# A change to a kernel

A Trainium2 kernel in raw Bass. Each change is traced through the code before it is run; then its result is given, and at the end why.

## The inputs

The reference program's inputs, by name, type and shape:

~~~text
L0_attn_x: float32 [1, 2048, 128]
L0_attn_Wq: float32 [128, 128]
L0_attn_Wk: float32 [128, 128]
L0_attn_Wv: float32 [128, 128]
L0_attn_Wo: float32 [128, 128]
L0_ffn_router_w: float32 [8, 128]
L0_ffn_gate_w: float32 [8, 352, 128]
L0_ffn_up_w: float32 [8, 352, 128]
L0_ffn_down_w: float32 [8, 128, 352]
L1_attn_w_qkv: float32 [128, 3072]
L1_attn_w_conv: float32 [16, 1, 13, 1]
L1_attn_w_fc: float32 [1024, 128]
L1_attn_b_fc: float32 [128]
L1_ffn_gate_w: float32 [8, 128]
L1_ffn_wg: float32 [8, 64, 128]
L1_ffn_wu: float32 [8, 64, 128]
L1_ffn_wd: float32 [8, 128, 64]
L1_ffn_sg: float32 [64, 128]
L1_ffn_su: float32 [64, 128]
L1_ffn_sd: float32 [128, 64]
~~~

## The kernel

This version passes the check below. Parts that the changes do not touch are left out, as marked.

~~~python
from contextlib import ExitStack
import concourse.bass as bass
from concourse import mybir
ALU = mybir.AluOpType
ACT = mybir.ActivationFunctionType
AX = mybir.AxisListType.X
F32 = mybir.dt.float32
BF16 = mybir.dt.bfloat16
I32 = mybir.dt.int32
NT = 16
NS = 32
NTS = 23
NSTRIP = 64
NW = 18
# ... lines 15 to 24 left out
        self.engine, self.sems, self.passed = engine, sems, {}
    def wait_ge(self, name, value):
        if value > self.passed.get(name, 0):
            self.engine.wait_ge(self.sems[name], value)
            self.passed[name] = value
def e3(v):
    return v.rearrange("p (c e) -> p c e", e=8)
def c3(v):
    return v.rearrange("p (c n) -> p c n", n=32)
def heads32(v):
    return v.rearrange("p (h n) -> p h n", n=32)
def over(v, n):
    return v.unsqueeze(2).to_broadcast([v.shape[0], v.shape[1], n])
class Memory:
    def __init__(self, nc, ctx):
        def sb(name, words, parts=128, dt=F32):
            return ctx.enter_context(nc.sbuf_tensor(name, [parts, words], dt))
# ... lines 42 to 47 stand in the diff
        X = self.X = sb("X", 16 * 139)
        XN = self.XN = sb("XN", 2048)
        XNT = self.XNT = sb("XNT", 2048)
        RA = self.RA = sb("RA", 16384)
        RB = self.RB = sb("RB", 8192)
        RC = self.RC = sb("RC", NS * 8 * 18 + 16)
        RD = self.RD = sb("RD", 4096)
        RE = self.RE = sb("RE", 4096)
        RP = self.RP = sb("RP", 6144)
        con = sb("con", 308)
        self.ident, self.sel, self.hmask = con[:, 0:128], con[:, 128:144], con[:, 144:148]
        self.ones4, self.centre = con[:, 148:180], con[:, 180:308]
        self.con = con
        self.wqk = sb("wqk", 256)
        self.wv = sb("wv", 128)
        self.wo = sb("wo", 136)
        self.won = sb("won", 128)
# ... lines 65 to 83 left out
        self.Xv, self.LGS = self.XL[:, :, 3:131], self.XL[:, :, 131:139]
        self.XNv = XN[:, :].rearrange("p (c d) -> p c d", d=128)
        self.XNTv = XNT[:, :].rearrange("p (c d) -> p c d", d=128)
        self.var = self.mv[:, :].rearrange("p (c two) -> p c two", two=2)
        self.KB = RA[:, 0:8192].rearrange("p (s h k) -> p s h k", h=4, k=32)
        self.VB = RA[:, 8192:16384].rearrange("p (s g f) -> p s g f", g=4, f=32)
# ... lines 90 to 103 left out
        self.CUM, self.cut = RC[:, 4424:4440].bitcast(BF16), RC[:, 4440:4448]
        self.GU = RA[:, 0:5632].rearrange("p (e n) -> p e n", e=8)
        self.DW = RB[:, 0:3072].rearrange("p (e k n) -> p e k n", e=8, k=3)
        self.WV = RB[:, 7168:8192]
        self.MM = [RA[:, 11264 + 2048 * k:13312 + 2048 * k].rearrange("p (j c d) -> p j c d", j=4, c=4)
# ... lines 109 to 113 left out
        self.W3 = RD[:, 0:1160]
        self.D3 = RD[:, 1160:1800].rearrange("p (k n) -> p k n", k=5)
        F = RP
        self.tc, self.PD, self.EB, self.TQ = F[0:1, 0:128], F[0:1, 128:136], F[0:1, 136:144], F[0:1, 144:152]
        self.tm = F[0:1, 152:216]
        self.ev8, self.evq = F[0:1, 216:216 + 8 * NTS], F[0:1, 400:400 + 8 * NTS]
        self.ends, self.went = F[0:1, 584:584 + NTS], F[0:1, 608:608 + NTS]
        self.XS = F[:, 1008:2056].rearrange("p (t d) -> p t d", d=131)
        self.XT = [F[:, 2056 + 128 * k:2184 + 128 * k] for k in range(2)]
        self.SG = [F[:, 2312 + 384 * k:2312 + 384 * k + 352] for k in range(2)]
        self.H = [F[:, 3080 + 384 * k:3464 + 384 * k] for k in range(2)]
        self.HT = [F[:, 3848 + 384 * k:4232 + 384 * k] for k in range(2)]
        self.Y = [F[:, 4616 + 130 * k:4746 + 130 * k] for k in range(4)]
        self.ID = F[:, 5136:5136 + NTS].bitcast(I32)
        self.IDF = F[:, 5160:5164]
        self.XH = [F[:, 5168 + 128 * k:5296 + 128 * k] for k in range(2)]
        self.XB = RP[:, 4096 + 1536:4096 + 1568]
        self.D1 = [RA[:, k:k + 512] for k in (8192, 8704, 9216, 15360)]
        self.AT = [RA[:, k:k + 512] for k in (9728, 10240, 10752, 15872)]
        self.CT = RA[:, 0:8192].rearrange("p (c n) -> p c n", c=4)
        self.E3 = [RP[:, 2048 * k:2048 * k + 2048] for k in range(2)]
        self.E3T = [RE[:, 2048 * k:2048 * k + 2048].rearrange("p (c n) -> p c n", c=16) for k in range(2)]
        self.A, self.B = RD[:, 1800:2312], RD[:, 2312:2824]
        self.BT = [RD[:, 2824 + 512 * k:3336 + 512 * k] for k in range(2)]
        F = RP[:, 4096:6144]
        self.a_, self.aT = F[:, 0:128], F[:, 128:256]
        self.ZZ = [F[:, 256:512], F[:, 512:768]]
        self.AZ, self.T1, self.T2, self.T3 = (F[:, 768 + 128 * k:896 + 128 * k] for k in range(4))
        self.AV = F[:, 1280:1536]
        self.sc2 = F[:, 1568:1600]
        self.AXT = sm[:, 0:512]
        self.ZT = sm[0:64, 512:1024]
        self.e2 = F[:, 1600:1728]
        self.G = RP[:, 0:512]
        self.ones_row = self.cst[0:1, 32:160]
        self.eye = self.cst[:, 160:192].unsqueeze(1).to_broadcast([128, 4, 32])
        self.sums3, self.rec3, self.nm3 = self.sc2[:, 27:31], sm[:, 1024:1028], sm[:, 1028:1032]
# ... lines 151 to 159 stand in the diff
        return self.P[b % 3][:, 480 * g + a:480 * g + a + n]
    def cells(self, b, h, n):
        return self.P[b % 3][:, 960 * h:960 * h + 960].rearrange("p (k z) -> p k z", k=2)[:, :, 0:n]
def keep_busy(e, m, n):
    for _ in range(n):
        e.matmul(m.PS[6][:, 0:256], m.ident, m.con[:, 0:256], start=True, stop=True)
NB = 22
SERVED = {0: 1, 5: 2, 9: 3}
def strips_of(b):
    return range(3 * b, min(3 * b + 3, NSTRIP))
def last_strip(k):
    return min(8 * k + 11, NSTRIP - 1)
def ends_in(k):
    return last_strip(k) // 3
def outputs_after(b):
    return [k for k in range(8) if min(ends_in(k) + (2 if k < 5 else 1), NB - 1) == b]
ROUTED = [(0, 4), (4, 8), (8, 12), (12, 14), (14, 16)]
RANKED = {2: 0, 4: 1, 6: 2, 7: 3}
def order_of_turns():
    turns = []
    for b in range(NB + 2):
        if b < NB:
            turns.append(("scores", b))
        if b in SERVED:
            turns.append(("serve", SERVED[b]))
# ... lines 185 to 189 left out
PAIRS = [(kind, k, h) for kind, k in TURNS for h in range(2 if kind in ("scores", "serve") else 1)]
def pair_of(kind, k, h=0):
    return 2 * (PAIRS.index((kind, k, h)) % 3)
def wait_pair(w, kind, k, h=0):
    n = PAIRS.index((kind, k, h)) - 3
    if n >= 0:
        kind, k, h = PAIRS[n]
        if kind == "scores":
            w.wait_ge("ad", 2 * k + h + 1)
        elif kind == "output":
# ... lines 200 to 202 left out
        elif kind == "square":
            w.wait_ge("me", 2 * k + 2)
        elif kind == "table":
# ... lines 206 to 233 left out
def attention0_tensor(e, w, S, m):
    PS, ident, XNTv = m.PS, m.ident, m.XNTv
    def turn0(b):
# ... lines 237 to 241 left out
        for k in range(4):
            t = e.transpose(PS[b % 2][:, 128 * k:128 * k + 128], m.XNv[:, 4 * b + k, :], ident)
        t.then_inc(S["tp0"], 1)
    def project(b):
        xt = m.XNT[:, 512 * b:512 * b + 512]
# ... lines 247 to 249 left out
        e.matmul(PS[2], m.wqk[:, 0:128], xt, start=True, stop=True).then_inc(S["mqk"], 1)
        w.wait_ge("qkc", 4 * b)
        e.matmul(PS[3], m.wqk[:, 128:256], xt, start=True, stop=True).then_inc(S["mqk"], 1)
# ... lines 253 to 260 left out
    def values(b):
# ... lines 262 to 264 left out
        for t_ in range(16):
            for h in range(4):
                t = e.matmul(bank[32 * h:32 * h + 32, 32 * t_:32 * t_ + 32],
                             m.XNT[:, 512 * b + 32 * t_:512 * b + 32 * t_ + 32], m.wv[:, 32 * h:32 * h + 32],
                             start=True, stop=True)
        t.then_inc(S["mv"], 1)
    def expand(b):
        for z in range(2):
            bank = finish_banks(m, b)[z]
            w.wait_ge("rnw", 2 * b + z + 1)
            for k in range(4):
                t = e.matmul(bank[:, 128 * k:128 * k + 128], m.RNX[:, 512 * z + 128 * k:512 * z + 128 * k + 128], ident,
# ... lines 277 to 289 left out
    def logits_in(b):
        w.wait_ge("ev0", b + 1)
        w.wait_ge("wre", 1)
        for k in range(4):
            t = e.matmul(PS[b % 2][:, 8 * k:8 * k + 8], XNTv[:, 4 * b + k, :], m.wrc, start=True, stop=True)
# ... lines 295 to 317 left out
    def scores(b):
# ... lines 319 to 324 left out
        for i in range(len(strips_of(b))):
# ... lines 326 to 329 left out
            for g in range(4):
                r = slice(32 * g, 32 * g + 32)
# ... lines 332 to 334 left out
    def pv(s):
# ... lines 336 to 338 left out
        while q < end:
# ... lines 340 to 344 left out
            for half in range(2):
                for g in range(4):
                    at = 256 * half + q % 256
                    t = e.matmul(sum_bank(m, k)[32 * g:32 * g + 32, at:at + stop - q],
# ... lines 349 to 361 left out
    def rank(i, bank):
        a, b = ROUTED[i]
        w.wait_ge("oh", 5 * i + 5)
        w.wait_ge("cps", 2)
        t = e.matmul(bank[:, 0:8 * (b - a)], m.tri[:, 0:128], m.OH[:, 8 * a:8 * b], start=True, stop=True)
        for c in range(a, b - 1):
            t = e.matmul(bank[:, 8 * (c + 1 - a):8 * (b - a)].rearrange("p (c e) -> p c e", e=8), m.tri[:, 128:256],
                         m.OH[:, 8 * c:8 * c + 8].unsqueeze(1).to_broadcast([128, b - c - 1, 8]), start=False, stop=True,
                         skip_group_check=True)
        if i:
            w.wait_ge("cu", 2 * i)
            t = e.matmul(bank[:, 0:8 * (b - a)].rearrange("p (c e) -> p c e", e=8), m.tri[:, 128:256],
                         m.CUM[:, 8 * i - 8:8 * i].unsqueeze(1).to_broadcast([128, b - a, 8]), start=False, stop=True,
                         skip_group_check=True)
        t.then_inc(S["rk"], 1)
    def square(x):
# ... lines 378 to 380 left out
        for c in range(4):
            for i in range(2):
                r, h = slice(64 * i, 64 * i + 64), 2 * c + x % 2
# ... lines 384 to 409 left out
def attention0_vector(e, w, S, m):
    X, PS = m.Xv, m.PS
    def norm0(b):
        f = slice(4 * b, 4 * b + 4)
# ... lines 414 to 420 left out
        e.tensor_scalar(m.sd0[:, f], m.var[:, f, 1], 1e-5, None, ALU.add).then_inc(S["va"], 1)
# ... lines 422 to 427 left out
    def roots(b):
        f = slice(128 * b, 128 * b + 128)
# ... lines 430 to 433 left out
    def normal(b):
        q = slice(128 + 512 * b, 640 + 512 * b)
# ... lines 436 to 443 left out
    def values():
        w.wait_ge("mv", 1)
        w.wait_ge("zvb", 2)
        for h in range(2):
            r = slice(32 * h, 32 * h + 32)
            e.tensor_copy(m.VB[r, 0:16, :, 8 * h:8 * h + 8], finish_banks(m, 0)[2][r, :].rearrange(
                "p (t g d) -> p t g d", g=4, d=8)).then_inc(S["vbv"], 1)
    def logits_in(b):
        f = slice(4 * b, 4 * b + 4)
        w.wait_ge("lxm", b + 1)
        w.wait_ge("sq", b + 1)
        e.tensor_tensor(m.LGS[:, 4 * b:4 * b + 4, :], PS[b % 2][:, 0:32].rearrange("p (c x) -> p c x", x=8), over(m.sd0[:, f], 8),
# ... lines 456 to 458 left out
    e.memset(m.RA[:, 8192:10240], 0.0).then_inc(S["zvb"], 1)
# ... lines 460 to 481 left out
    def biased(b, h):
# ... lines 483 to 487 left out
        at = 512 * pair_of("scores", b, h)
        bank = m.PSA[:, at:at + 1024].rearrange("p (k z) -> p k z", k=2)[:, :, 0:160 * n]
        out = m.cells(b, h, 160 * n)
        bias = m.BIAS[:, 320 * h:320 * h + 320].rearrange("p (k c) -> p k c", k=2)
        e.tensor_tensor(out.rearrange("p k (i c) -> p k i c", i=n), bank.rearrange("p k (i c) -> p k i c", i=n),
                        bias.unsqueeze(2).to_broadcast([128, 2, n, 160]), ALU.add).then_inc(S["ad"], 1)
    def normed(k):
# ... lines 495 to 503 left out
        e.transpose(m.RT, m.RS.rearrange("p (j h) -> p j h", h=4).unsqueeze(3).to_broadcast([128, 8, 4, 8])
# ... lines 505 to 507 left out
    def finished(k):
        w.wait_ge("mwo", k + 1)
        w.wait_ge("lx", 4)
        e.tensor_tensor(m.XL[:, 2 * k:2 * k + 2, 3:139], out_bank(m, k)[:, 0:272].rearrange("p (z d) -> p z d", z=2),
                        m.XL[:, 2 * k:2 * k + 2, 3:139], ALU.add).then_inc(S["x1"], 1)
# ... lines 513 to 519 left out
    def spread(k):
        w.wait_ge("bn1", 4 * k + 4)
        e.tensor_scalar(m.sd[:, 2 * k:2 * k + 2], m.XL[:, 2 * k:2 * k + 2, 2], 1e-5, None, ALU.add).then_inc(S["va"], 1)
    def scaled(k):
        c = slice(2 * k, 2 * k + 2)
# ... lines 525 to 529 left out
    def choose(i):
        a, b = ROUTED[i]
        n = b - a
        val = e3(m.val[:, 0:8 * n])
        w.wait_ge("x1", b // 2)
        w.wait_ge("ldr", 16)
        e.tensor_reduce(m.mx[:, 0:n], m.LGS[:, a:b, :], AX, ALU.max).then_inc(S["oh"], 1)
        w.wait_ge("oh", 5 * i + 1)
        e.tensor_tensor(val, m.LGS[:, a:b, :], over(m.mx[:, 0:n], 8), ALU.is_equal).then_inc(S["oh"], 1)
        w.wait_ge("oh", 5 * i + 2)
        e.tensor_tensor(val, val, w8.unsqueeze(1).to_broadcast([128, n, 8]), ALU.mult).then_inc(S["oh"], 1)
        w.wait_ge("oh", 5 * i + 3)
        e.tensor_reduce(m.m2[:, a:b], val, AX, ALU.max).then_inc(S["oh"], 1)
        w.wait_ge("oh", 5 * i + 4)
        e.tensor_tensor(e3(m.OH[:, 8 * a:8 * b]), w8.unsqueeze(1).to_broadcast([128, n, 8]), over(m.m2[:, a:b], 8),
                        ALU.is_equal).then_inc(S["oh"], 1)
    def count(i):
        a, b = ROUTED[i]
        w.wait_ge("oh", 5 * i + 5)
        e.tensor_reduce(m.cut, m.OH[:, 8 * a:8 * b].rearrange("p (c e) -> p e c", e=8), AX, ALU.add).then_inc(S["cu"], 1)
# ... lines 550 to 552 left out
        else:
            e.tensor_tensor(m.CUM[:, 8 * i:8 * i + 8], m.CUM[:, 8 * i - 8:8 * i], m.cut, ALU.add).then_inc(S["cu"], 1)
    def place(i):
# ... lines 556 to 558 left out
        e.tensor_tensor(e3(m.pl[:, 0:8 * n]), e3(rank_bank(m, i)[:, 0:8 * n]), e3(m.OH[:, 8 * a:8 * b]),
                        ALU.mult).then_inc(S["ps"], 1)
        w.wait_ge("ps", 3 * i + 1)
        e.tensor_reduce(m.mx[:, 4:4 + n], e3(m.pl[:, 0:8 * n]), AX, ALU.add).then_inc(S["ps"], 1)
        w.wait_ge("ps", 3 * i + 2)
        e.scalar_tensor_tensor(m.POS[:, a:b], m.m2[:, a:b], 2048.0, m.mx[:, 4:4 + n], ALU.mult,
                               ALU.add).then_inc(S["ps"], 1)
    for kind, b in TURNS:
        if kind == "scores":
# ... lines 568 to 574 left out
        elif kind == "output":
# ... lines 576 to 581 left out
            if b == 6:
                spread(6)
# ... lines 584 to 591 left out
    spread(7)
# ... lines 593 to 599 left out
def newton_step(e, w, S, m, a, b, k, name, base, after, value):
    x, y, u = m.sd[:, a:b], m.rs[:, a:b], m.nt[:, a:b]
    if k == 0:
        w.wait_ge(after, value)
        e.tensor_scalar(x, m.var[:, a:b, 1], 1e-5, None, ALU.add).then_inc(S[name], 1)
        return
    w.wait_ge(name, base + k)
    if k == 1:
        e.tensor_scalar(y.bitcast(I32), x.bitcast(I32), -0.5, float(0x5f3759df), ALU.mult, ALU.add).then_inc(S[name], 1)
# ... lines 609 to 612 left out
    else:
        e.scalar_tensor_tensor(y, u, 1.5, y, ALU.add, ALU.mult).then_inc(S[name], 1)
def attention0_scalar(e, w, S, m):
    PS = m.PS
    def root(b):
        f = slice(4 * b, 4 * b + 4)
        w.wait_ge("va", b + 1)
        e.activation(m.sd0[:, f], m.sd0[:, f], ACT.Sqrt).then_inc(S["sq"], 1)
    def turned0(b):
        w.wait_ge("tp0", b + 1)
        e.activation(m.XNT[:, 512 * b:512 * b + 512], PS[b % 2], ACT.Copy).then_inc(S["ev0"], 1)
    def projected(b, z):
        f = slice(512 * z, 512 * z + 512)
        w.wait_ge("mqk", 2 * b + z + 1)
        e.activation(m.QK[b][:, f], PS[2 + z], ACT.Copy).then_inc(S["qkc"], 1)
# ... lines 628 to 633 left out
    def values(b, heads):
# ... lines 635 to 637 left out
        for h in heads:
            r = slice(32 * h, 32 * h + 32)
            e.activation(m.VB[r, 16 * b:16 * b + 16, :, 8 * h:8 * h + 8],
                         bank[r, :].rearrange("p (t g d) -> p t g d", g=4, d=8), ACT.Copy).then_inc(S["vba"], 1)
# ... lines 642 to 649 left out
    e.activation(m.wrc, PS[7][:, 0:8], ACT.Copy).then_inc(S["wre"], 1)
    w.wait_ge("wrm", 2)
    e.activation(m.wo[:, 128:136], PS[7][:, 8:16], ACT.Copy).then_inc(S["wre"], 1)
# ... lines 653 to 662 left out
    e.activation(m.KB[:, 0:16, 2, :], m.KN.rearrange("p (t k) -> p t k", k=32), ACT.Copy,
# ... lines 664 to 675 left out
    def out(k):
# ... lines 677 to 679 left out
        e.activation(m.EV[k % 2], sum_bank(m, k), ACT.Copy).then_inc(S["evo"], 1)
    def square(x):
        for i in range(2):
            w.wait_ge("mp2", x + 1)
            e.activation(m.MM[x // 2][:, 2 * (x % 2) + i, :, :], PS[pair_of("square", x) + i].rearrange(
                "p (c d) -> p c d", c=4), ACT.Copy).then_inc(S["me"], 1)
    for kind, b in TURNS:
        if kind == "scores":
# ... lines 688 to 692 left out
        elif kind == "serve":
# ... lines 694 to 696 left out
    def root1(k):
        f = slice(2 * k, 2 * k + 2)
# ... lines 699 to 709 left out
def attention0_gpsimd(e, w, S, m):
    def wide(b):
        w.wait_ge("rn", 2 * b + 2)
        w.wait_ge("rnx", 2 * b)
        for z in range(2):
            a = 128 * b + 64 * z
            e.tensor_copy(m.RNX[:, 512 * z:512 * z + 512].rearrange("p (h d) -> p h d", d=8),
                          over(m.RN[:, a:a + 64], 8)).then_inc(S["rnw"], 1)
# ... lines 718 to 724 left out
    e.memset(m.RA[:, 10240:16384], 0.0).then_inc(S["zvb"], 1)
    def norm(g):
        f = slice(4 * g, 4 * g + 4)
        x, y, u = m.sd[:, f], m.rs[:, f], m.nt[:, f]
        w.wait_ge("bn1", 16 * g // 2 + 8)
        e.tensor_scalar(x, m.XL[:, f, 2], 1e-5, None, ALU.add).then_inc(S["np"], 1)
        w.wait_ge("np", 16 * g + 1)
        e.tensor_scalar(y.bitcast(I32), x.bitcast(I32), -0.5, float(0x5f3759df), ALU.mult, ALU.add).then_inc(S["np"], 1)
        for k in range(3):
# ... lines 734 to 738 left out
            e.tensor_scalar(u, u, -0.5, 1.5, ALU.mult, ALU.add).then_inc(S["np"], 1)
# ... lines 740 to 782 left out
def experts0_tensor(e, w, S, m):
    PS, ident = m.PS, m.ident
# ... lines 785 to 792 left out
    def turn(n):
# ... lines 794 to 798 left out
        e.transpose(PS[0][:, 0:128], m.XH[n % 2], ident).then_inc(S["trx"], 1)
    def up(n):
# ... lines 801 to 806 left out
    def turn_hidden(n):
# ... lines 808 to 810 left out
        for k in range(3):
            t = e.transpose(PS[6][:, 128 * k:128 * k + 128], m.H[n % 2][:, 128 * k:128 * k + 128], ident)
        t.then_inc(S["ht"], 1)
    def down(n):
# ... lines 815 to 821 left out
    for n in range(NTS + 3):
        if n < NTS:
            turn(n)
        if 1 <= n <= NTS:
            up(n - 1)
        if 2 <= n <= NTS + 1:
            turn_hidden(n - 2)
        if n >= 3:
            down(n - 3)
# ... lines 831 to 834 left out
    for d in range(16):
# ... lines 836 to 838 left out
        t = e.transpose(PS[d // 4][:, 128 * (d % 4):128 * (d % 4) + 128], m.XNv[:, d, :], ident)
# ... lines 840 to 842 left out
def experts0_vector(e, w, S, m):
    PS = m.PS
    PD, EB, ev3 = m.PD, m.EB, e3(m.ev8)
# ... lines 846 to 848 left out
    e.tensor_tensor(tc, over(count_bank(m)[0:1, 0:8], 16), m.cst[0:1, 8:24].unsqueeze(1).to_broadcast([1, 8, 16]),
                    ALU.is_gt).then_inc(S["tb"], 1)
    w.wait_ge("tb", 1)
    e.tensor_reduce(PD, tc, AX, ALU.add).then_inc(S["tb"], 1)
    w.wait_ge("tb", 2)
    e.tensor_tensor(e3(m.tm), PD.unsqueeze(1).to_broadcast([1, 8, 8]), e3(m.cst[0:1, 192:256]),
                    ALU.mult).then_inc(S["tb"], 1)
    e.tensor_scalar(m.TQ, PD, 128.0, 2048.0, ALU.mult, ALU.add).then_inc(S["tb"], 1)
    w.wait_ge("tb", 4)
    e.tensor_reduce(EB, e3(m.tm), AX, ALU.add).then_inc(S["tb"], 1)
    w.wait_ge("tb", 5)
    e.tensor_tensor(ev3, EB.unsqueeze(1).to_broadcast([1, NTS, 8]), over(m.cst[0:1, 8:8 + NTS], 8),
                    ALU.is_le).then_inc(S["tb"], 1)
    w.wait_ge("tb", 6)
    e.tensor_tensor(e3(m.evq), ev3, m.TQ.unsqueeze(1).to_broadcast([1, NTS, 8]), ALU.mult).then_inc(S["tb"], 1)
    w.wait_ge("tb", 7)
    e.tensor_reduce(m.went, e3(m.evq), AX, ALU.add).then_inc(S["tb"], 1)
    w.wait_ge("tb", 8)
    e.scalar_tensor_tensor(m.ROW, m.cst[0:1, 8:8 + NTS], 16384.0, m.went, ALU.add, ALU.subtract).then_inc(S["tb"], 1)
    e.tensor_reduce(m.ends, ev3, AX, ALU.add).then_inc(S["tb"], 1)
    w.wait_ge("tb", 10)
    e.tensor_scalar(m.EID, m.ends, 7.0, None, ALU.min).then_inc(S["tb"], 1)
    for k in range(2):
        e.memset(m.H[k][:, 352:384], 0.0).then_inc(S["hz"], 1)
    def places(n):
# ... lines 874 to 880 left out
        e.scalar_tensor_tensor(m.ID[:, n:n + k], v, -1.0, u, ALU.add, ALU.add).then_inc(S["idc"], 1)
    def up(n):
# ... lines 883 to 885 left out
        e.tensor_tensor(m.H[n % 2][:, 0:352], m.SG[n % 2], PS[4 + n % 2][:, 0:352], ALU.mult).then_inc(S["hh"], 1)
    def result(n):
# ... lines 888 to 891 left out
        e.tensor_tensor(Y[:, 2:130], PS[7][:, 0:128], m.XS[:, n % 8, 3:131], ALU.add).then_inc(S["ye"], 1)
# ... lines 893 to 896 left out
    for n in range(NTS + 3):
        if n < NTS and n % 4 == 0:
            places(n)
        if 1 <= n <= NTS:
            up(n - 1)
# ... lines 902 to 905 left out
    e.tensor_scalar(m.sd[:, :], m.XL[:, :, 2], 1e-5, None, ALU.add).then_inc(S["va"], 1)
# ... lines 907 to 910 left out
    for d in range(16):
        if APPLY[d] == "v":
            e.tensor_scalar(m.XNv[:, d, :], m.Xv[:, d, :], m.XL[:, d, 1:2], m.rs[:, d:d + 1],
# ... lines 914 to 916 left out
def experts0_scalar(e, w, S, m):
    PS = m.PS
    def turned(n):
        w.wait_ge("trx", n + 1)
        w.wait_ge("gu", n - 1)
        e.activation(m.XT[n % 2], PS[0][:, 0:128], ACT.Copy).then_inc(S["xe"], 1)
    def gate(n):
        w.wait_ge("gu", n + 1)
        w.wait_ge("hh", n - 1)
        e.activation(m.SG[n % 2], PS[2 + n % 2][:, 0:352], ACT.Silu).then_inc(S["sg"], 1)
    def hidden(n):
        w.wait_ge("ht", n + 1)
        w.wait_ge("dd", n - 1)
        e.activation(m.HT[n % 2], PS[6][:, 0:384], ACT.Copy).then_inc(S["he"], 1)
# ... lines 931 to 936 left out
    for n in range(NTS + 2):
# ... lines 938 to 941 left out
        if 1 <= n <= NTS:
            gate(n - 1)
        if n >= 2:
            hidden(n - 2)
# ... lines 946 to 950 left out
    for d in range(16):
        if APPLY[d] == "a":
            e.activation(m.XNv[:, d, :], m.Xv[:, d, :], ACT.Identity, bias=m.nt[:, d:d + 1],
                         scale=m.rs[:, d:d + 1]).then_inc(S["xn2a"], 1)
    e.activation(m.sd0[:, 0:1], m.zero[:, 0:1], ACT.Exp).then_inc(S["warm"], 1)
    for g in range(4):
        w.wait_ge("tp2", g + 1)
        e.activation(m.XNT[:, 512 * g:512 * g + 512], PS[g], ACT.Copy).then_inc(S["ev2"], 1)
def experts0_gpsimd(e, w, S, m):
    for n in range(NTS):
        if n == NTS - 8:
            w.wait_ge("ldt", 48)
            e.tensor_tensor(m.TZ[:, :, 6:134], m.TZ[:, :, 6:134], m.ident.unsqueeze(1).to_broadcast([128, 16, 128]),
                            ALU.add).then_inc(S["tz"], 1)
# ... lines 965 to 968 left out
    for d in range(16):
# ... lines 970 to 972 left out
        e.tensor_tensor(m.Xv[:, d, :], m.Xv[:, d, :], m.bfc[:, :], ALU.add).then_inc(S["xbias"], 1)
# ... lines 974 to 977 left out
def window_for(c):
    return min(NW - 1, max(0, -(-(128 * (c + 1) - 122) // 116)))
class Tail:
    def __init__(self, order):
        self.order, self.open, self.normed, self.ready = order, [], set(), set()
    def norms(self, g):
        self.open.append([("norm", g, k) for k in range(15)])
    def router(self, z):
        self.open.append([("router", z, k) for k in range(20)])
    def step(self, k=2):
        while self.open and k:
            if self.open[0]:
                name, g, x = self.open[0].pop(0)
                self.order.append((name, g, x))
                if name == "norm" and x >= 11:
                    self.normed.add(4 * g + x - 11)
                self.open.append(self.open.pop(0))
            else:
                name = self.open.pop(0)
            k -= 1
def last_stages():
    main = []
    for c in range(4):
        main += [[("land", c, 0)], [("land", c, 1)]]
        if c == 0:
            main.append([])
        if c:
            main += [[("tokens", c - 1, 0)], [("tokens", c - 1, 1)]]
        main.append([("turn", c, 0)])
        if c:
            main.append([("values", c - 1, 0)])
# ... lines 1009 to 1012 left out
    main += [*finish[0:10], [("norms", 0, 0)], *finish[10:14], [("logits", 0, 0)], [("norms", 1, 0)], *finish[14:17],
             [("logits", 1, 0)], [("norms", 2, 0)]]
    pinv = [[("sums", 0, 0)], [("start", 0, 0)]] + [[("pinv", it, k)] for it in range(6) for k in range(4)]
    wins = []
    for x in range(NW + 3):
        step = []
        if x < NW:
            step.append(("scores", x, 0))
        if 1 <= x <= NW:
            step.append(("weights", x - 1, 0))
        if x >= 3:
            step.append(("convolve", x - 3, 0))
        wins.append(step)
    streams, ends, leads, ahead = [main, pinv, wins], [len(main), end, end + 8], [0, 0, 1], [0, 0, 0]
    coarse = []
    for n in range(len(main)):
        for k, x in enumerate(streams):
            while ahead[k] < min(len(x), (n + 1 + leads[k]) * len(x) // (ends[k] + leads[k])):
                coarse += x[ahead[k]]
                ahead[k] += 1
    order = []
    tail = Tail(order)
    def turn_norms(g, bank):
        while 4 * g + 3 not in tail.normed:
            tail.step(1)
        order.append(("norms", g, bank))
    def logits(g):
        order.append(("logits", g, 0))
        if g % 2:
            tail.router(g // 2)
    for step in coarse:
        name, c, _ = step
        if name == "finish":
            if c < 16:
                order.append(("final", c, 0))
            if 1 <= c <= 16:
                order.append(("stats", c - 1, 0))
            if c >= 2:
                order.append(("aggregate", c - 2, 0))
                if c % 4 == 1:
                    tail.norms((c - 2) // 4)
            tail.step(4)
        elif name == "norms":
            turn_norms(c, 4)
        elif name == "logits":
# ... lines 1058 to 1078 stand in the diff
    def side(k, bank, bank2):
        for j in range(4):
            t = e.matmul(PS[bank][32 * j:32 * j + 32, :], m.XB, m.MM[k][:, j, :, :], start=True, stop=True)
        t.then_inc(S["sd"], 1)
        keep_busy(e, m, 1)
        w.wait_ge("sde", k + 1)
        for c in range(4):
            t = e.transpose(PS[bank2][:, 128 * c:128 * c + 128], m.BT[k][:, 128 * c:128 * c + 128], ident)
        t.then_inc(S["sdt"], 1)
        keep_busy(e, m, 1)
    def heads_mm(out, lhs, rhs):
        for h in range(16):
            j, c = h % 4, h // 4
            r, f = slice(32 * j, 32 * j + 32), slice(32 * c, 32 * c + 32)
            t = e.matmul(PS[7][r, out + 32 * c:out + 32 * c + 32], lhs[r, f], rhs[r, f], start=True, stop=True)
        t.then_inc(S["pm_"], 1)
    w.wait_ge("xb", 1)
    w.wait_ge("ev2", 4)
# ... lines 1097 to 1105 left out
    for name, c, x in ORDER:
        if name == "sums":
            w.wait_ge("pz", 1)
            e.transpose(PS[7][0:1, 128:256], m.sc2[:, 20:21], ident)
            e.transpose(PS[7][0:1, 256:384], m.sc2[:, 21:22], ident).then_inc(S["p0p"], 1)
# ... lines 1111 to 1118 left out
        elif name == "land":
            for g in (2 * x, 2 * x + 1):
# ... lines 1121 to 1123 left out
                t = e.matmul(PS[g], m.B[:, 128 * c:128 * c + 128], m.XNT[:, 512 * g:512 * g + 512], start=True, stop=True)
            if x:
                t.then_inc(S["s3"], 1)
        elif name == "turn":
            w.wait_ge("ex3", c + 1)
            for g in range(4):
                for k in range(4):
                    kk = 4 * g + k
                    t = e.transpose(PS[g][:, 128 * k:128 * k + 128], m.E3[c % 2][:, 128 * kk:128 * kk + 128], ident)
# ... lines 1133 to 1150 left out
        elif name == "scores":
# ... lines 1152 to 1154 left out
            e.matmul(PS[5], m.XNT[:, a:a + 128], m.A, start=True, stop=True).then_inc(S["s1"], 1)
        elif name == "convolve":
# ... lines 1157 to 1159 left out
            w.wait_ge("cte", c)
# ... lines 1161 to 1166 left out
        elif name == "value_products":
# ... lines 1168 to 1171 left out
            for j in range(4):
                r = slice(32 * j, 32 * j + 32)
# ... lines 1174 to 1177 left out
        elif name == "output_products":
            w.wait_ge("zte", 4)
            w.wait_ge("ldt", 48)
            for h in range(16):
                j, k = h % 4, h // 4
                t = e.matmul(PS[4][32 * j:32 * j + 32, 128 * k:128 * k + 128],
                             m.ZT[:, 128 * j + 32 * k:128 * j + 32 * k + 32], m.WF[:, h, :], start=True, stop=True)
            t.then_inc(S["zt"], 1)
        elif name == "final":
            w.wait_ge("ge", 1)
            w.wait_ge("cte", window_for(c) + 1)
            w.wait_ge("x3", c - 3)
            w.wait_ge("zte", 4)
            for k in range(4):
                t = e.matmul(PS[c % 4][:, 0:128], m.CT[:, k, 128 * c:128 * c + 128], m.G[:, 128 * k:128 * k + 128],
                             start=k == 0, stop=k == 3)
# ... lines 1194 to 1199 stand in the diff
            t.then_inc(S["tp2"], 1)
        elif name == "logits":
            w.wait_ge("ev2", c + 5)
            w.wait_ge("ldw3", 32)
            w.wait_ge("pz", 27)
            if c >= 2:
                w.wait_ge("lgr", 1)
# ... lines 1207 to 1240 stand in the diff
    PS, sc2 = m.PS, m.sc2
    e2, a_, aT = m.e2, m.a_, m.aT
    def row(v):
        return over(v, 32)
    w.wait_ge("sd", 2)
    e.tensor_reduce(sc2[:, 0:4], c3(PS[7][:, 0:128]), AX, ALU.max).then_inc(S["p0"], 1)
    w.wait_ge("p0", 1)
    e.tensor_tensor(c3(e2), c3(PS[7][:, 0:128]), row(sc2[:, 0:4]), ALU.subtract).then_inc(S["p0"], 1)
    w.wait_ge("p0a", 1)
    e.tensor_reduce(sc2[:, 8:12], c3(e2), AX, ALU.add).then_inc(S["p0"], 1)
    w.wait_ge("p0", 3)
    e.reciprocal(sc2[:, 4:8], sc2[:, 8:12]).then_inc(S["p0"], 1)
    w.wait_ge("p0", 4)
    e.tensor_tensor(c3(a_), c3(e2), row(sc2[:, 4:8]), ALU.mult).then_inc(S["p0"], 1)
    w.wait_ge("p0", 5)
    e.transpose(aT, a_).then_inc(S["p0"], 1)
    w.wait_ge("p0", 6)
    e.tensor_reduce(sc2[:, 12:16], c3(a_), AX, ALU.add).then_inc(S["p0"], 1)
    e.tensor_reduce(sc2[:, 16:20], c3(aT), AX, ALU.add).then_inc(S["p0"], 1)
    w.wait_ge("p0", 8)
    e.tensor_reduce(sc2[:, 20:22], sc2[:, 12:20].rearrange("p (z c) -> p z c", z=2), AX, ALU.max).then_inc(S["pz"], 1)
    for name, c, x in ORDER:
# ... lines 1263 to 1311 left out
        elif name == "scores":
# ... lines 1313 to 1318 left out
            e.tensor_tensor(heads32(m.D1[c % 4]), bv, over(m1, 32), ALU.subtract).then_inc(S["sb1"], 1)
        elif name == "weights":
            m1 = m.M1[c % 4]
            w.wait_ge("e1", c + 1)
            e.tensor_reduce(m1, heads32(m.D1[c % 4]), AX, ALU.add).then_inc(S["sum1"], 1)
# ... lines 1324 to 1330 left out
        elif name == "final":
            w.wait_ge("fm", c + 1)
            w.wait_ge("xbias", c + 1)
            e.tensor_tensor(m.Xv[:, c, :], PS[c % 4][:, 0:128], m.Xv[:, c, :], ALU.add).then_inc(S["x3"], 1)
        elif name == "stats":
            w.wait_ge("x3", c + 1)
            e.bn_stats(m.st[:, 6 * c:6 * c + 6], m.Xv[:, c, :]).then_inc(S["bs2"], 1)
        elif name == "aggregate":
            w.wait_ge("bs2", NTS + c + 1)
            e.bn_aggr(m.mv[:, 2 * c:2 * c + 2], m.st[:, 6 * c:6 * c + 6]).then_inc(S["ba2"], 1)
        elif name == "norm":
            if x < 11:
                newton_step(e, w, S, m, 4 * c, 4 * c + 4, x, "nw", 11 * c, "ba2", NTS + 4 * c + 4)
            else:
                d = 4 * c + x - 11
                w.wait_ge("nw", 11 * c + 11)
                e.tensor_scalar(m.XNv[:, d, :], m.Xv[:, d, :], m.mv[:, 2 * d:2 * d + 1], m.rs[:, d:d + 1],
# ... lines 1348 to 1367 stand in the diff
    lg, pr, oh, p2, cw = m.PS[7][:, 128 + 64 * z:192 + 64 * z], m.pr[:, f], m.oh2[:, f], m.p2[:, f], m.cw[:, f]
    w8 = m.cst[:, 0:8].unsqueeze(1).to_broadcast([128, 8, 8])
    name = f"r2{z}"
    if k == 0:
        w.wait_ge("lm", 2 * z + 2)
        e.tensor_reduce(a, e3(lg), AX, ALU.max).then_inc(S[name], 1)
        return
    if k == 1:
        w.wait_ge(name, 1)
        e.tensor_tensor(e3(pr), e3(lg), over(a, 8), ALU.subtract).then_inc(S["lgr"], 1)
        return
    if k == 2:
        w.wait_ge("rexp", z + 1)
        e.tensor_reduce(a, e3(pr), AX, ALU.add).then_inc(S[name], 1)
        return
    w.wait_ge(name, k - 1)
    if k == 3:
        i = e.reciprocal(b, a)
    elif k == 4:
        i = e.tensor_tensor(e3(pr), e3(pr), over(b, 8), ALU.mult)
    elif k == 5:
        i = e.tensor_copy(p2, pr)
    elif k in (6, 13):
        i = e.tensor_reduce(a, e3(p2), AX, ALU.max)
    elif k in (7, 14):
        i = e.tensor_tensor(e3(oh), e3(p2), over(a, 8), ALU.is_equal)
    elif k in (8, 15):
        i = e.tensor_tensor(e3(oh), e3(oh), w8, ALU.mult)
    elif k in (9, 16):
        i = e.tensor_reduce(b, e3(oh), AX, ALU.max)
    elif k in (10, 17):
        i = e.tensor_tensor(e3(oh), w8, over(b, 8), ALU.is_equal)
    elif k == 11:
        i = e.tensor_tensor(cw, oh, pr, ALU.mult)
    elif k == 12:
        i = e.scalar_tensor_tensor(p2, oh, -4.0, p2, ALU.mult, ALU.add)
# ... lines 1404 to 1410 stand in the diff
    def side(k, bank, bank2, dst):
        w.wait_ge("sd", 2 * k + 1)
        e.activation(m.BT[k], PS[bank], ACT.Copy, scale=1.0 / 512).then_inc(S["sde"], 1)
        w.wait_ge("sdt", k + 1)
        e.activation(dst, PS[bank2], ACT.Copy).then_inc(S["be"], 1)
    side(0, 2, 3, m.B)
    side(1, 4, 5, m.A)
    w.wait_ge("p0", 2)
    e.activation(m.e2, m.e2, ACT.Exp, scale=1.0 / 64).then_inc(S["p0a"], 1)
    for name, c, x in ORDER:
        if name == "land":
            if x:
                w.wait_ge("mx3", c + 1)
                if c >= 2:
                    w.wait_ge("tt3", 4 * (c - 1))
                e.activation(m.E3[c % 2], m.PSA[:, 0:2048], ACT.Exp, bias=m.nm3[:, c:c + 1],
                             accum_out=m.sums3[:, c:c + 1]).then_inc(S["ex3"], 1)
        elif name == "turn":
            for g in (1, 3):
# ... lines 1430 to 1432 left out
                e.activation(m.E3T[c % 2][:, 4 * g:4 * g + 4, :], PS[g].rearrange("p (k n) -> p k n", k=4),
                             ACT.Copy).then_inc(S["evt1"], 1)
        elif name == "tokens":
            if x:
                w.wait_ge("ax", c + 1)
                e.activation(m.AXT[:, 128 * c:128 * c + 128], PS[4][:, 128 * c:128 * c + 128],
                             ACT.Copy).then_inc(S["axe"], 1)
        elif name == "scores":
            w.wait_ge("sb1", c + 1)
            e.activation(m.D1[c % 4], m.D1[c % 4], ACT.Exp).then_inc(S["e1"], 1)
        elif name == "convolve":
            a, lo, hi = window(c)
            w.wait_ge("cv", c + 1)
            e.activation(m.CT[:, :, a + lo:a + hi], PS[6].rearrange("p (c n) -> p c n", c=4)[:, :, 0:hi - lo],
                         ACT.Copy).then_inc(S["cte"], 1)
        elif name == "value_products":
            for j in range(4):
                w.wait_ge("zt", j + 1)
                w.wait_ge("ave", 4)
                e.activation(m.ZT[:, 128 * j:128 * j + 128], PS[j][0:64, 0:128], ACT.Copy).then_inc(S["zte"], 1)
        elif name == "norms":
            w.wait_ge("tp2", c + 5)
            e.activation(m.XNT[:, 512 * c:512 * c + 512], PS[x], ACT.Copy).then_inc(S["ev2"], 1)
        elif name == "router" and x == 2:
# ... lines 1457 to 1472 stand in the diff
            w.wait_ge("rec", c + 1)
# ... lines 1474 to 1484 stand in the diff
        e.dma_start(m.Xv[:, 4 * g:4 * g + 4, :], xv[:, 4 * g:4 * g + 4, :]).then_inc(S[f"ldx{g}"], 16)
    load_x(0)
    e.dma_start(m.con[:, :], t["con"]).then_inc(S["ldc"], 16)
    e.dma_start(m.wqk[:, :], t["wqk"]).then_inc(S["ldw"], 16)
    load_x(1)
    load_x(2)
    load_x(3)
    e.dma_start(m.wv[:, :], t["wv"]).then_inc(S["ldw2"], 16)
    e.dma_start(m.rt[:, :], t["rt"]).then_inc(S["ldw2"], 16)
    e.dma_start(m.won[:, :], t["won"]).then_inc(S["ldw2"], 16)
    e.dma_start(m.wo[:, 0:128], t["wo"]).then_inc(S["ldw2"], 16)
    e.dma_start(m.BIAS, t["bias"]).then_inc(S["ldb"], 16)
    e.dma_start(m.cst[:, :], t["cst"]).then_inc(S["ldr"], 16)
    e.dma_start(m.trif, t["tri"]).then_inc(S["ldt0"], 16)
    w.wait_ge("zvb", 2)
    for k in range(NFILL):
        e.dma_start(m.xs_fill[:, 1572 * k:1572 * k + 1572], m.RA[:, 14336:15908]).then_inc(S["xsz"], 16)
# ... lines 1502 to 1507 left out
    e.dma_start(m.W3, t["w3"]).then_inc(S["ldw3"], 16)
    e.dma_start(m.RD[:, 1160:1800], t["d3"]).then_inc(S["ldw3"], 16)
    w.wait_ge("sc", 15)
    e.dma_start(m.RA[:, 0:5632], t["gu"]).then_inc(S["ldgu"], 16)
    w.wait_ge("scat", 256)
    w.wait_ge("tb", ROW_MADE)
    for n in range(NTS):
        if n >= 8:
            w.wait_ge("ye", n - 7)
            w.wait_ge("idc", 2 * ((n - 8) // 4) + 2)
        if n == 8:
            w.wait_ge("ad", 2 * NB)
            w.wait_ge("cps", 2)
            w.wait_ge("rnx", 8)
            w.wait_ge("x1", 8)
            e.dma_start(m.TZ, t["tz"]).then_inc(S["ldt"], 16)
            e.dma_start(m.WF, t["wf"]).then_inc(S["ldt"], 16)
        row = e.value_load(m.ROW[0:1, n:n + 1], min_val=0, max_val=9 * 2048 - 128)
        e.dma_start(m.XS[:, n % 8, :], m.xs[bass.ds(row, 128), :]).then_inc(S[f"ldxs{n % 8 // 2}"], 16)
    for n in range(NTS - 4, NTS):
# ... lines 1528 to 1533 stand in the diff
        e.dma_start(m.out.rearrange("(c p) d -> p c d", p=128)[:, a:n + 1, :], m.Xv[:, a:n + 1, :]).then_inc(S["out"], 16)
        a = n + 1
    w.wait_ge("out", 80)
def build(nc, t, out):
    with ExitStack() as ctx:
        S = Sems(nc, ctx)
        m = Memory(nc, ctx)
        m.out = out
        block = ctx.enter_context(nc.Block())
        @block.sync
        def _(e):
            loads(e, Waits(e, S), S, m, t)
        @block.tensor
        def _(e):
            w = Waits(e, S)
            attention0_tensor(e, w, S, m)
# ... lines 1550 to 1627 left out
def kernel(**inputs):
# ... lines 1629 to 1632 left out
    t = {k: nc.dram_tensor(f"in_{k}", v.shape, mybir.dt.from_np(v.dtype), kind="ExternalInput").ap()
         for k, v in arrays.items()}
    out = nc.dram_tensor("out_0", (2048, 128), F32, kind="ExternalOutput").ap()
# ... lines 1636 to 1638 left out
~~~

## The check

Each version is built for the chip and then run in the instruction-level simulator with its race detector on. The run must end, and the outputs must be finite and agree with the reference within bounds. A version can fail by a data race, a semaphore race, a deadlock, NaN or inf, wrong values, a read of memory that it has not written, or a refusal by the build. The simulator fills memory that was never written with NaN and refuses most reads of bytes that still belong to an earlier tile.

## Change 1, to the kernel above

~~~diff
--- before.py
+++ after.py
@@ -42,6 +42,7 @@
         self.xs = nc.dram_tensor("xs", (9 * 2048, 131), F32, kind="Internal").ap()
         self.ys = nc.dram_tensor("ys", (2048 + NTS * 128, 130), F32, kind="Internal").ap()
         self.xs_fill = self.xs.rearrange("(p k) d -> p (k d)", p=128)
+        self.cwt = nc.dram_tensor("cwt", (2, 8, 1024), F32, kind="Internal").ap()
         self.ys_v = self.ys[0:2048, :].rearrange("(c p) d -> p c d", p=128)
         PSA = self.PSA = ctx.enter_context(nc.psum_tensor("ps", [128, 4096], F32))
         PS = self.PS = [PSA[:, 512 * i:512 * i + 512] for i in range(8)]
@@ -151,9 +152,11 @@
         self.M1 = [sm[:, 1040 + 16 * k:1056 + 16 * k] for k in range(4)]
         self.R1_ = [sm[:, 1104 + 16 * k:1120 + 16 * k] for k in range(4)]
         F = RP
-        self.SG2 = [F[:, 512 + 576 * k:1088 + 576 * k] for k in range(2)]
-        self.H2 = [F[:, 1664 + 576 * k:2240 + 576 * k] for k in range(2)]
-        self.HT2 = [F[:, 2816 + 640 * k:3456 + 640 * k] for k in range(2)]
+        self.SG2 = [F[:, 512 + 512 * k:1024 + 512 * k] for k in range(2)]
+        self.HU = [F[:, 1536 + 512 * k:2048 + 512 * k] for k in range(2)]
+        self.cwT = [F[0:64, 2560 + 128 * k:2688 + 128 * k] for k in range(2)]
+        self.HW = [RA[:, 2560 * k:2560 * k + 2560].rearrange("p (k n) -> p k n", k=5) for k in range(2)]
+        self.CWB = [RA[:, 8192 + 4096 * k:12288 + 4096 * k].rearrange("p (k n) -> p k n", k=4) for k in range(2)]
         self.pr, self.oh2, self.p2, self.cw = (F[:, 4096 + 128 * k:4224 + 128 * k] for k in range(4))
         self.rm1, self.rm2 = F[:, 4608:4624], F[:, 4624:4640]
     def cell(self, b, g, a, n):
@@ -1058,21 +1061,28 @@
             logits(c)
         else:
             order.append(step)
-    for n in range(18):
-        if n == 1:
-            logits(2)
-            turn_norms(3, 6)
-            logits(3)
-        if n <= 1:
-            while ("router", n, 19) not in order:
+    while ("router", 0, 19) not in order:
+        tail.step()
+    order.append(("spread", 0, 0))
+    for g in range(4):
+        for k in range(5):
+            order.append(("hidden", g, k))
+            if g == 0 and k == 1:
+                logits(2)
+                turn_norms(3, 6)
+                logits(3)
+            if g == 0 and k == 1:
+                tail.step(10)
+            while (g, k) == (0, 2) and ("router", 1, 19) not in order:
                 tail.step()
-        if n < 16:
-            order.append(("up", n, 0))
-        if 1 <= n <= 16:
-            order.append(("turn_hidden", n - 1, 0))
-        if n >= 2:
-            order.append(("down", n - 2, 0))
+            if g == 0 and k == 3:
+                order.append(("spread", 1, 0))
+            if g and k:
+                order.append(("down", g - 1, k - 1))
+    order += [("down", 3, t) for t in range(4)]
     return order
+def hidden_rows(k):
+    return (slice(1024, 1088), slice(1088, 1152)) if k == 0 else (slice(128 * k - 128, 128 * k), slice(384 + 128 * k, 512 + 128 * k))
 ORDER = last_stages()
 def attention1_tensor(e, w, S, m):
     PS, ident = m.PS, m.ident
@@ -1194,6 +1204,8 @@
             t.then_inc(S["fm"], 1)
         elif name == "norms":
             w.wait_ge("ev2", c + 4)
+            if x == 6:
+                w.wait_ge("cwe", 1)
             for d in range(4 * c, 4 * c + 4):
                 w.wait_ge("xn3", d + 1)
                 t = e.transpose(PS[x][:, 128 * (d % 4):128 * (d % 4) + 128], m.XNv[:, d, :], ident)
@@ -1207,34 +1219,32 @@
             for d in range(4 * c, 4 * c + 4):
                 t = e.matmul(PS[7][:, 128 + 8 * d:136 + 8 * d], m.XNTv[:, d, :], m.W3[:, 1152:1160], start=True, stop=True)
             t.then_inc(S["lm"], 1)
-        elif name == "up":
-            xt = m.XNTv[:, c, :]
-            w.wait_ge("ev2", c // 4 + 5)
+        elif name == "spread":
+            w.wait_ge(f"r2{c}", 19)
+            w.wait_ge("cte", NW)
+            if c:
+                w.wait_ge("ev2", 8)
+            e.transpose(PS[6][0:64, 0:128], m.p2[:, 64 * c:64 * c + 64], ident).then_inc(S["cwt"], 1)
+        elif name == "hidden":
+            i, n = 5 * c + x, 128 if x else 64
+            xt = m.XNT[:, 512 * c:512 * c + 512]
+            w.wait_ge("ev2", c + 5)
             w.wait_ge("x3", 16)
-            w.wait_ge("sg2", 2 * (c - 1))
-            w.wait_ge("hh2", 2 * (c - 1))
-            e.matmul(PS[c % 2], xt, m.W3[:, 0:512], start=True, stop=True)
-            w.wait_ge("hh2", 2 * c)
-            w.wait_ge("sg2", 2 * c)
-            w.wait_ge("ev2", 7)
-            e.matmul(PS[4][:, 0:128], xt, m.W3[:, 1024:1152], start=True, stop=True).then_inc(S["g2"], 1)
-            e.matmul(PS[2 + c % 2], xt, m.W3[:, 512:1024], start=True, stop=True).then_inc(S["g2"], 1)
-        elif name == "turn_hidden":
-            H = m.H2[c % 2]
-            w.wait_ge("hw2", c + 1)
-            w.wait_ge("he3", c)
-            w.wait_ge("he2", c)
+            w.wait_ge("sg2", i - 1)
+            gate, other = hidden_rows(x)
+            e.matmul(PS[i % 2][0:n, :], m.W3[:, gate], xt, start=True, stop=True).then_inc(S["g2"], 1)
+            w.wait_ge("hh2", i - 1)
+            e.matmul(PS[2 + i % 2][0:n, :], m.W3[:, other], xt, start=True, stop=True).then_inc(S["g2"], 1)
+        elif name == "down":
+            w.wait_ge("hh2", 5 * c + 1)
+            w.wait_ge("hw2", 4 * c + 4)
+            w.wait_ge("x4", 4 * c + x - 3)
+            w.wait_ge("cwe", 2)
             w.wait_ge("lgr", 2)
-            for k in range(4):
-                e.transpose(PS[5][:, 128 * k:128 * k + 128], H[:, 128 * k:128 * k + 128], ident)
-            e.transpose(PS[7][0:64, 0:128], H[:, 512:576], ident).then_inc(S["ht2"], 1)
-        elif name == "down":
-            w.wait_ge("he3", c + 1)
-            w.wait_ge("he2", c + 1)
-            w.wait_ge("x4", c)
+            w.wait_ge("ev2", 8)
             for k in range(5):
-                K = 128 if k < 4 else 64
-                t = e.matmul(PS[6][:, 0:128], m.HT2[c % 2][0:K, 128 * k:128 * k + 128], m.D3[0:K, k, :],
+                K = 128 if k else 64
+                t = e.matmul(PS[4 + x][:, 0:128], m.HW[c % 2][0:K, k, 128 * x:128 * x + 128], m.D3[0:K, (k + 4) % 5, :],
                              start=k == 0, stop=k == 4)
             t.then_inc(S["dd2"], 1)
 def attention1_vector(e, w, S, m):
@@ -1348,20 +1358,22 @@
                                 ALU.subtract, ALU.mult).then_inc(S["xn3"], 1)
         elif name == "router":
             router_step(e, w, S, m, c, x)
-        elif name == "up":
-            SG, H = m.SG2[c % 2], m.H2[c % 2]
-            w.wait_ge("sg2", 2 * c + 2)
-            w.wait_ge("g2", 2 * c + 2)
-            w.wait_ge("ht2", c - 1)
-            e.tensor_tensor(H[:, 512:576], SG[:, 512:576], PS[4][:, 64:128], ALU.mult).then_inc(S["hh2"], 1)
-            e.tensor_tensor(H[:, 0:512], SG[:, 0:512], PS[2 + c % 2], ALU.mult).then_inc(S["hh2"], 1)
-        elif name == "turn_hidden":
-            w.wait_ge("ht2", c + 1)
-            w.wait_ge("dd2", c - 1)
-            e.tensor_copy(m.HT2[c % 2][0:64, 512:640], PS[7][0:64, 0:128]).then_inc(S["he2"], 1)
+        elif name == "hidden":
+            i, n = 5 * c + x, 128 if x else 64
+            w.wait_ge("sg2", i + 1)
+            w.wait_ge("g2", 2 * i + 2)
+            if x:
+                r = 4 * c + x - 1
+                w.wait_ge("hw2", r - 1)
+                H = m.HU[r % 2]
+            else:
+                w.wait_ge("dd2", 4 * c - 4)
+                H = m.HW[c % 2][0:64, 0, :]
+            e.tensor_tensor(H, m.SG2[i % 2][0:n, :], PS[2 + i % 2][0:n, :], ALU.mult).then_inc(S["hh2"], 1)
         elif name == "down":
-            w.wait_ge("dd2", c + 1)
-            e.tensor_tensor(m.Xv[:, c, :], PS[6][:, 0:128], m.Xv[:, c, :], ALU.add).then_inc(S["x4"], 1)
+            d = 4 * c + x
+            w.wait_ge("dd2", d + 1)
+            e.tensor_tensor(m.Xv[:, d, :], PS[4 + x][:, 0:128], m.Xv[:, d, :], ALU.add).then_inc(S["x4"], 1)
 def router_step(e, w, S, m, z, k):
     f = slice(64 * z, 64 * z + 64)
     a, b = m.rm1[:, 8 * z:8 * z + 8], m.rm2[:, 8 * z:8 * z + 8]
@@ -1404,7 +1416,7 @@
     elif k == 18:
         i = e.tensor_tensor(oh, oh, pr, ALU.mult)
     else:
-        i = e.tensor_tensor(cw, cw, oh, ALU.add)
+        i = e.tensor_tensor(p2.rearrange("p (e c) -> p c e", c=8), e3(cw), e3(oh), ALU.add)
     i.then_inc(S[name], 1)
 def attention1_scalar(e, w, S, m):
     PS = m.PS
@@ -1457,16 +1469,14 @@
             pr = m.pr[:, 64 * c:64 * c + 64]
             w.wait_ge("lgr", c + 1)
             e.activation(pr, pr, ACT.Exp).then_inc(S["rexp"], 1)
-        elif name == "up":
-            SG = m.SG2[c % 2]
-            w.wait_ge("g2", 2 * c + 1)
-            w.wait_ge("hh2", 2 * (c - 1))
-            e.activation(SG[:, 0:512], PS[c % 2], ACT.Silu).then_inc(S["sg2"], 1)
-            e.activation(SG[:, 512:576], PS[4][:, 0:64], ACT.Silu).then_inc(S["sg2"], 1)
-        elif name == "turn_hidden":
-            w.wait_ge("ht2", c + 1)
-            w.wait_ge("dd2", c - 1)
-            e.activation(m.HT2[c % 2][:, 0:512], PS[5], ACT.Copy).then_inc(S["he3"], 1)
+        elif name == "spread":
+            w.wait_ge("cwt", c + 1)
+            e.activation(m.cwT[c], PS[6][0:64, 0:128], ACT.Copy).then_inc(S["cwe"], 1)
+        elif name == "hidden":
+            i, n = 5 * c + x, 128 if x else 64
+            w.wait_ge("g2", 2 * i + 1)
+            w.wait_ge("hh2", i - 1)
+            e.activation(m.SG2[i % 2][0:n, :], PS[i % 2][0:n, :], ACT.Silu).then_inc(S["sg2"], 1)
 def attention1_gpsimd(e, w, S, m):
     for name, c, x in ORDER:
         if name == "weights":
@@ -1474,11 +1484,14 @@
             w.wait_ge("cv", c - 3)
             e.tensor_tensor(heads32(m.AT[c % 4]), heads32(m.D1[c % 4]), over(m.R1_[c % 4], 32),
                             ALU.mult).then_inc(S["at1"], 1)
-        elif name == "up":
-            hv = m.H2[c % 2][:, 0:512].rearrange("p (e f) -> p e f", e=8)
-            w.wait_ge("hh2", 2 * c + 2)
-            w.wait_ge(f"r2{c // 8}", 19)
-            e.tensor_tensor(hv, hv, over(m.cw[:, 8 * c:8 * c + 8], 64), ALU.mult).then_inc(S["hw2"], 1)
+        elif name == "hidden" and x:
+            r = 4 * c + x - 1
+            w.wait_ge("hh2", 5 * c + x + 1)
+            w.wait_ge("dd2", 4 * c - 4)
+            w.wait_ge("cwb", 32 * (c // 2 + 1))
+            at = 512 * (c % 2)
+            e.tensor_tensor(m.HW[c % 2][:, x, :], m.HU[r % 2], m.CWB[c // 2][:, x - 1, at:at + 512],
+                            ALU.mult).then_inc(S["hw2"], 1)
 def loads(e, w, S, m, t):
     xv = t["x"].rearrange("(c p) d -> p c d", p=128)
     def load_x(g):
@@ -1528,6 +1541,15 @@
         w.wait_ge(f"yst{n % 4}", 16 * (n // 4 + 1))
     for g in range(4):
         e.dma_start(m.XL[:, 4 * g:4 * g + 4, 1:131], m.ys_v[:, 4 * g:4 * g + 4, :]).then_inc(S[f"gat{g}"], 16)
+    for z in range(2):
+        w.wait_ge("cwe", z + 1)
+        w.wait_ge("cte", NW)
+        e.dma_start(m.cwt[z].rearrange("e (c p) -> (e c) p", c=8), m.cwT[z]).then_inc(S["cws"], 16)
+        w.wait_ge("cws", 16 * z + 16)
+        for i in range(2):
+            source = m.cwt[z].rearrange("(k i) n -> i k n", i=2)[i]
+            e.dma_start(m.CWB[z][64 * i:64 * i + 64, :, :], source.unsqueeze(0).to_broadcast([64, 4, 1024])
+                        ).then_inc(S["cwb"], 16)
     a = 0
     for n in (3, 7, 11, 14, 15):
         w.wait_ge("x4", n + 1)
~~~

### Trace

1. The hunks in order.
 - Memory: a DRAM tensor `cwt` (2, 8, 1024).
 - Views: SG2 at RP 512:1536, HU at 1536:2560, cwT at 2560:2816 on 64 partitions, HW at RA 0:5120, CWB at RA 8192:16384.
 - Order: `spread`, `hidden` (4 groups by 5) and `down` (4 by 4) replace up/turn_hidden/down. `hidden_rows` is new.
 - Tensor: `norms` on bank 6 waits `cwe` 1. Spread uses PS[6], hidden PS[0..3], down PS[4..7].
 - Vector: hidden products and down sums. Router step 19 writes p2 permuted.
 - Scalar: cwT copy (`cwe`) and Silu (`sg2`).
 - Pool: HW product (`hw2`), after `cwb`.
 - Sync: cwT to `cwt` (`cws`), then broadcasts to CWB (`cwb`).

2. Is the weight layout right? Step 19 writes `p2.rearrange("p (e c) -> p c e", c=8)`, so column 8e+c. The transpose gives row 8e+c, and `"e (c p) -> (e c) p"` stores expert e, token 128c+p. The source `"(k i) n -> i k n"` picks expert 2k+i for partitions 64i to 64i+63. Hidden x=1 takes W3 columns 0:128, experts 0 and 1, and reads CWB slot 0. Group c reads columns 512*(c%2) of CWB[c//2]. This agrees.

3. Are the matmul shapes right? x=0 takes W3 1024:1088 and 1088:1152, with n=64. x=4 takes 384:512 and 896:1024. Each output is [n, 512], one fp32 bank. Down k=0 uses K=64 and D3 index 4; k=1 to 4 use indices 0 to 3. The sum matches the old D3 order.

4. Are old bytes still in use? HW lies on CT, but tensor hidden waits `x3` 16, after every final matmul, and the HW writers wait for `g2` or `hh2` after that. CWB lies on D1 and AT. Sync waits `cte` 18, after the last convolve matmul, which comes after the softmax work. SG2, HU and cwT lie on E3, whose printed readers are transposes earlier in tensor order, and G at RP 0:512 is untouched. The views in lines 109 to 113 are left out.

5. PS[6]: spread 0 waits `cte` 18, norms 3 waits `cwe` 1, spread 1 waits `ev2` 8, and down waits `cwe` 2 and `ev2` 8. PS[7]: down waits `lgr` 2, after the last read of the logits. Bank 4+x is reused after `x4` 4c+x-3. For c=1, x=0 that is 1, the read of tile 0. These close.

6. Double buffers. i=0 and 1 start free. i=2 waits `sg2` 1 and `hh2` 1, the releases of i=0. The last, i=19, waits 18 of each. Vector HU at r=2 waits `hw2` 1, and at r=15 waits 14. HW for c=2 waits `dd2` 4, and for c=3 waits 8, the end of group c-2. The lag is right.

7. Is there a deadlock at the start? Order: router 0, spread 0, hidden 0,0 and 0,1, logits 2, norms 3, logits 3, hidden 0,2, rest of router 1, hidden 0,3, spread 1, hidden 0,4. Norms 3 needs `cwe` 1, which scalar gives at spread 0, earlier in its order. Vector hidden 0,3 needs `hw2` 1, which needs `cwb` 32, which needs `cwe` 1 only. Down(0,0) stands after hidden(1,1) and needs `hw2` 4 and `cwe` 2, both reachable. No cycle appears.

8. DRAM `cwt`: the store increments `cws`, sync waits 16*z+16 before the broadcast reads, and it waits 16 before issuing the second store. So each `cws` value has one meaning.

9. `cwb` has four DMAs of 16: two for z=0 and two for z=1. Pool waits `w.wait_ge("cwb", 32 * (c // 2 + 1))`, so 32 for groups 0 and 1. Can a z=1 increment help to meet 32? Sync never waits on `cwb`. Before z=1's broadcasts it waits only `cwe` 2 and `cws` 32. The question is whether `cwe` 2 depends on Pool having passed 32.

10. `cwe` 2 comes from scalar at spread 1, after scalar hidden 0,3, which waits `g2` 7 and `hh2` 2. `hh2` 2 is vector hidden 0,1, at r=0 with wait `hw2` -1, hence none. Tensor spread 1 waits `r21` 19, `cte` and `ev2` 8. Tensor hidden 0,3 before it waits `sg2` 2 and `hh2` 2. `r21` 19 is on vector after hidden 0,2, at r=1, which waits `hw2` 0. The first vector wait on an `hw2` value above 0 is hidden 0,3, after router 1 has ended. So `cwe` 2 needs no `hw2`, and Pool may still stand at `cwb` 32.

11. Does queue order close it? All four DMAs leave from sync. The Trainium skill's DMA page says completion is not FIFO per issuing engine, and that each DMA's engines post their increments independently. It warns that two DMAs in flight on one semaphore can let a wait pass before the earlier one has landed. The `cws` 32 wait covers the second store only, not z=0's broadcasts. Increments from z=1 can therefore stand in for missing ones of z=0, and Pool would read CWB[0] early. The wait for 64 is sound, since it takes all four.

12. Legality: Pool touches only SBUF, each vector product has one PSUM input, and scalar reads PSUM into SBUF. The CWB and HW operands are [128, 512]. Lines 15 to 24, which make the semaphores, are left out, so the new names cannot be checked there.

13. Layout, banks and buffer lags hold. The one open place is the wait for `cwb` 32, which z=0's and z=1's unordered DMA increments can both meet. In simulated time z=0 may well land first, so values need not go wrong, but the missing order exists on every schedule. The forecast is a semaphore race reported on `cwb`. Should the detector take same-queue DMAs as ordered, the version would pass.

Verdict before the run: it fails with a semaphore race (chance of passing: 24 in 100).

### Result

The version passed the check.

## Why change 1 passed

A near version deadlocked:

~~~text
DeadlockException: Deadlock detected!
simulate(): machine quiescent with 37 timeline(s) still parked — deadlock:
  core 0 I-452: parked on SemWait { wait: SyncWait { sync_type: semaphore, id: 139, ant_name: Some("s_cwe"), wait_mode: sem_ge_imm, wait_value: Some(2), wait_reg: None }, receive_overhead_ns: 0 }
  core 0 I-4559: parked on SemWait { wait: SyncWait { sync_type: semaphore, id: 224, ant_name: Some("s_r21"), wait_mode: sem_ge_imm, wait_value: Some(19), wait_reg: None }, receive_overhead_ns: 29 }
[cut]
~~~

From that version to this one:

~~~diff
--- before.py
+++ after.py
@@ -1072,6 +1072,8 @@
                 turn_norms(3, 6)
                 logits(3)
-            if g == 0 and k in (1, 2):
+            if g == 0 and k == 1:
                 tail.step(10)
+            while (g, k) == (0, 2) and ("router", 1, 19) not in order:
+                tail.step()
             if g == 0 and k == 3:
                 order.append(("spread", 1, 0))
~~~

The most fragile place is the hand-built order. Tensor's spread 1 waits `w.wait_ge(f"r2{c}", 19)`, so all 20 steps of router 1 must stand in ORDER before `("hidden", 0, 4)`, whose matmuls tensor issues only after that spread and for which vector waits. The near version gave `tail.step(10)` at k = 1 and again at k = 2, a budget of exactly 20. In `Tail.step`, `k -= 1` is also paid when `self.open.pop(0)` discards an empty list. A list used up earlier stays in `open` as an empty until it comes to the front. Here that is likely router 0's, since the shorter list of norms 3 is discarded while router 0 is still being emitted. So fewer than 20 router steps come out. Nothing calls `tail.step` afterwards, so step 19 is never emitted.

The message fits: one instruction is parked on `s_r21` at 19, likely tensor's spread 1, and one on `s_cwe` at 2, likely sync's wait for z=1.

This version loops `while (g, k) == (0, 2) and ("router", 1, 19) not in order:`. It ends only with the step present, before k = 3 appends the spread. Vector issues step 19 after hidden 0,2, whose `hw2` wait is 0, so no cycle forms. The rule comes from the code; the message confirms it.

The trace in hindsight. Step 11 went wrong: "The `cws` 32 wait covers the second store only, not z=0's broadcasts." The Trainium skill's DMA page says a semaphore increment lands only after every earlier write from that SDMA engine, across its queues. The z=1 store and z=0's broadcasts each have 64 as slowest dimension, which gives 16 engines, the same ones. The full 32 on `cws` therefore implies that z=0's broadcast writes have landed before z=1's are issued. Step 13's "exists on every schedule" falls with it. The warning about two DMAs in flight on one semaphore was applied without checking this wait against that rule. How the checker orders these DMAs is not shown, and the chip was not run.

Step 7 wrote "rest of router 1" and found no cycle, correctly, but never ran `Tail.step` or named the `while` that guarantees all 20 steps. The real risk was closed by assumption.

To carry over. When a generated order feeds a semaphore wait, count the emitted steps against the waited value, including budget spent on empty lists. Before calling a shared DMA semaphore ambiguous, check whether a full wait on a later DMA over the same engines already orders the earlier writes.
